# A change to a kernel

A Trainium2 kernel in raw Bass. Each change is traced through the code before it is run; then its result is given, and at the end why.

## The inputs

From the reference program:

~~~python
kernel_name = 'mk_decoder_postln_d1_seqx_r8_f45a67'
~~~

The reference program's inputs, by name, type and shape:

~~~text
x: float32 [64, 64, 128]
ctx_1024: float32 [64, 64, 128]
L0_attn_w_qc: float32 [128, 32]
L0_attn_w_qup: float32 [32, 512]
L0_attn_w_k: float32 [128, 64]
L0_attn_w_v: float32 [128, 64]
L0_attn_g_qnorm: float32 [64]
L0_attn_g_knorm: float32 [64]
L0_attn_w_gate: float32 [64, 3]
L0_attn_b_gate: float32 [3]
L0_attn_sink_logit: float32 [8]
L0_attn_w_out_group: float32 [2, 256, 64]
L0_attn_w_out: float32 [128, 128]
L0_xattn_Wq: float32 [128, 128]
L0_xattn_bq: float32 [128]
L0_xattn_Wk: float32 [128, 128]
L0_xattn_bk: float32 [128]
L0_xattn_Wv: float32 [128, 128]
L0_xattn_bv: float32 [128]
L0_xattn_Wo: float32 [128, 128]
L0_xattn_bo: float32 [128]
L0_ffn_norm_scale: float32 [128]
L0_ffn_gate_w: float32 [128, 8]
L0_ffn_gate_b: float32 [8]
L0_ffn_mlp1_w: float32 [8, 128, 512]
L0_ffn_mlp1_b: float32 [8, 512]
L0_ffn_mlp2_w: float32 [8, 256, 128]
L0_ffn_mlp2_b: float32 [8, 128]
~~~

## The kernel

This version passes the check below. Parts that the changes do not touch are left out, as marked.

~~~python
import math
import numpy as np
import concourse.bass as bass
from concourse import mybir
from concourse.alu_op_type import AluOpType as ALU
from contextlib import ExitStack
F32 = mybir.dt.float32
BF16 = mybir.dt.bfloat16
F32R = mybir.dt.float32r
U32 = mybir.dt.uint32
I32 = mybir.dt.int32
HIGH = 0xFFFFF000
ACT = mybir.ActivationFunctionType
AX = mybir.AxisListType
P = 128
T = 64
NEG = -1.0e30
CAP = 4096
# ... lines 19 to 25 stand in the diff
PART_PAIRS = tuple(n + 4 for t, n in PARTS)
PAIRS = sum(PART_PAIRS)
LISTS = (0, 8 * P * SPLIT + P)
DISP = 8 * CAP + 2 * P
SIGMA7 = 1.0 / (1.0 + math.exp(-1.702 * 7.0))
class Count:
    def __init__(self, eng, sem):
        self.eng, self.sem, self.n, self.shift = eng, sem, 0, None
    def add(self, ins):
        self.n += 1
        ins.then_inc(self.sem, 1)
        return self.n
    def upto(self, n):
        self.eng.wait_ge(self.sem, n if self.shift is None else self.shift + n)
    def settle(self):
        self.upto(self.n)
class Tile:
    def __init__(self, at, lag):
        i, u, unroll, tiles = at
        self.i, self.c, self.unroll = i, u - lag, unroll
        self.static = isinstance(i, int)
        self.t = i * unroll + self.c
        self.live = not self.static or 0 <= self.t < tiles
        self.u2, self.u4 = self.c % 2, self.c % 4
    def wait(self, eng, sem, per=1):
        eng.wait_ge(sem, (self.t + 1) * per)
    def free(self, eng, sem, ahead, per=1):
        if not self.static or self.t >= ahead:
            eng.wait_ge(sem, (self.t + 1 - ahead) * per)
    def ring(self, sems, back=0):
        return sems[(self.c - back) % len(sems)]
    def wait_ring(self, eng, sems, per, back=0):
        if not self.static or self.t >= back:
            n = len(sems)
            eng.wait_ge(self.ring(sems, back), (self.i * (self.unroll // n) + (self.c - back) // n + 1) * per)
def both(eng, own, cross, offset, tiles):
    at = lambda s: (s // 4, s % 4, 4, tiles)
# ... lines 63 to 66 left out
    for s in range(offset, offset + tiles + CROSS_LAG):
        if s < tiles + OWN_LAG:
# ... lines 69 to 71 left out
def woven(eng, own, cross, experts, tiles, pair_first):
    at = lambda s: (s // 4, s % 4, 4, tiles)
    slot = own(eng)
    for s in range(OFFSET):
        slot(at(s))
    next_slot, end = cross(eng)
    for s in range(OFFSET, OFFSET + WEAVE):
        if s < tiles + OWN_LAG:
            slot(at(s))
        next_slot(at(s - OFFSET))
    begin, pair, finish = experts(eng)
    begin()
    for n in range(PAIRS + 2):
        if pair_first:
            pair(n)
        if WEAVE + n < tiles + CROSS_LAG:
# ... lines 88 to 95 left out
def attention(nc, ctx, ps, x, xT, table, table64, table32, v_dram, x1, tiles, later, disp):
    H, D, W = 8, 64, 69
# ... lines 98 to 100 left out
    def sem(name):
        return ctx.enter_context(nc.semaphore("a_" + name))
    tab, tab64, tab32, Pm, mT, wc, PT, xt, r = columns(
        later.free_rows, 512 + TABLES["table"], TABLES["table64"], TABLES["table32"], 2 * H * D, 4 * P, 4 * P, 4 * P, 4 * P,
        2 * P)
    tab64, tab32 = tab64[0:D, :], tab32[0:32, :]
    qk, ta = columns(later.keys, 40 * D, 9 * 32)
    tb, KB, kd, qT, VB = columns(later.high, 9 * 32, 4 * W, 4 * D, 8 * P, 8 * P)
    sq, xTt = columns(later.shifted, 18 * (D + 1), 4 * P)
# ... lines 110 to 116 left out
    KB = KB.rearrange("p (b q w) -> p b q w", b=2, q=2)
    kd = kd.rearrange("p (b h d) -> p b h d", b=2, h=2)
    qT = qT.rearrange("p (b c n) -> p b c n", b=2, c=4)
    VB = VB.rearrange("p (b q n) -> p b q n", b=4, q=2)
    E = later.weights.rearrange("p (b h d) -> p b h d", b=4, h=H)
    wqkv = tab[:, 0:640]
    gq, gk, gqc, wgate, bg, snk, cos, sin, maskf, idf = columns(
        tab[:, 640:], D, D, 1, 3, 3, H, 32, 32, GW, P)
    wogT, wout = (v.rearrange("p (g f) -> p g f", g=2) for v in columns(tab64[:, :], 512, 2 * P))
    wqcT, wqup = columns(tab32[:, :], P, H * D)
    gg = sb("gg", [P, 2, D])
# ... lines 128 to 146 left out
    wt = sb("wt", [P, H, 3])
    pa = sb("pa", [P, 2, H])
    pc = sb("pc", [P, 2, H, 2])
    st = sb("st", [P, 6])
    mv = sb("mv", [P, 2, 2])
    ve = sb("ve", [P, 1])
    rs = sb("rs", [P, 2])
    xo = sb("xo", [P, 2, P])
    flat = ps[:, 0:2, :].rearrange("p a b -> p (a b)")
    ps_qk = flat[:, 0:9 * D].rearrange("p (h d) -> p h d", d=D)
    ps_qkv = flat[:, 0:10 * D].rearrange("p (h d) -> p h d", d=D)
    ps_y = ps[:, 1, 256:256 + P]
    ps_qT, ps_kT = ps[:, 2, :], ps[:, 3, 0:P]
    ps_S = ps[:, 4:6, 0:GW]
    ps_Sh = ps_S.rearrange("p a (h w) -> p a h w", w=W)
    ps_mx = ps[:, 4, 320:320 + H]
    ps_PT, ps_mT = ps[:, 6, :], ps[:, 7, :]
    loaded, factors_in = sem("loaded"), sem("factors_in")
    made = sem("made")
# ... lines 166 to 172 stand in the diff
    turned, qT_copied, kT_copied, k_means = sem("turned"), sem("qT_copied"), sem("kT_copied"), sem("k_means")
    scored, maxed, exped, args, small_exp = sem("scored"), sem("maxed"), sem("exped"), sem("args"), sem("small_exp")
# ... lines 175 to 180 stand in the diff
        if t + 7 < tiles:
            return rinv[:, (t + 7) % 4, 9:10], inv_rms, t + 8
        return rs[:, t % 2:t % 2 + 1], ln_rstd, t + 8 - tiles
    def sync(sp):
        sp.dma_start(tab32[:, :], table32).then_inc(factors_in, 16)
        loads = [(tab[:, 512:], table), (tab64[:, :], table64)]
        assert len(loads) == NLOAD
        for dst, src in loads:
            sp.dma_start(dst, src).then_inc(loaded, 16)
        def load(t):
            if t >= 4:
                sp.wait_ge(projected, t - 3)
            sp.dma_start(xTt[:, t % 4, :], xT[:, t * P:t * P + P]).then_inc(xT_in[t % 4], 16)
        load(0)
        load(1)
        def slot(at):
            a = Tile(at, 0)
            if a.t + 2 < tiles:
                load(a.t + 2)
            f = Tile(at, 5)
            if f.live:
                f.free(sp, y_added, 4)
                sp.dma_start(xt[:, f.u4, :], x[bass.ds(f.t * P, P), :]).then_inc(f.ring(x_in), 16)
            n = a.t - 18
            if a.live and 0 <= n < len(later.loads):
                if n == 0:
                    sp.wait_ge(later.cleared, 9)
# ... lines 208 to 217 left out
            b = Tile(at, 1)
            if b.live:
                b.wait(sp, kqv_copied)
                sp.dma_start(v_dram[bass.ds(b.t * P, P), :], qk[:, b.u4, 9, :]).then_inc(b.ring(v_kept), 16)
            e = Tile(at, 5)
            if e.live:
                e.wait_ring(sp, v_kept, 16)
                e.free(sp, summed, 4)
                for h in range(2):
                    sp.dma_start(VB[D * h:D * h + D, e.u4, :, D * h:D * h + D],
                                 v_dram[e.t * P:e.t * P + P, :].rearrange("(q k) d -> k q d", q=2)
                                 ).then_inc(e.ring(v_spread), 16)
            g = Tile(at, 10)
# ... lines 231 to 234 left out
    def tensor(pe):
# ... lines 236 to 245 left out
        def slot(at):
            a, d, e, h, k = (Tile(at, n) for n in (0, 3, 4, 7, 8))
# ... lines 248 to 255 left out
            if e.live:
                if e.t == 0:
                    pe.wait_ge(made, 1)
                e.wait(pe, qT_copied)
# ... lines 260 to 264 left out
                for c in range(4):
                    for g in range(2):
                        for q in range(2):
                            last = nc.tensor.matmul(
                                ps_Sh[D * q:D * q + D, g, c, :],
                                qT[D * g:D * g + D, e.u2, c, D * q:D * q + D],
                                KB[D * g:D * g + D, e.u2, q, :],
                                start=False, stop=True, skip_group_check=True)
                last.then_inc(scored, 1)
            if d.live:
                d.wait(pe, roped)
                d.wait(pe, k_normed)
                d.free(pe, qT_copied, 1)
                d.free(pe, kT_copied, 1)
                for c in range(4):
                    nc.tensor.transpose(ps_qT[:, c * P:(c + 1) * P],
                                        qk[:, d.u4, 2 * c:2 * c + 2, :].rearrange("p h d -> p (h d)"), idf[:, :])
                nc.tensor.transpose(ps_kT, kd[:, d.u2, :, :].rearrange("p h d -> p (h d)"),
                                    idf[:, :]).then_inc(turned, 1)
            if k.live:
                k.wait(pe, mT_copied)
                k.free(pe, y_added, 1)
                before = Tile(at, 1)
# ... lines 288 to 292 left out
            if a.live:
                a.wait_ring(pe, xT_in, 16)
                a.free(pe, squared, 1)
                if k.live:
                    k.wait(pe, y_added)
                nc.tensor.matmul(flat[:, 0:512], xTt[:, a.u4, :], wqkv[:, 0:512], start=True, stop=True)
                nc.tensor.matmul(flat[:, 512:640], xTt[:, a.u4, :], wqkv[:, 512:640],
# ... lines 300 to 302 left out
            if h.live:
# ... lines 304 to 308 left out
                for q in range(2):
                    last = nc.tensor.matmul(
                        ps_mT.rearrange("p (c t) -> p c t", c=4)[:, :, D * q:D * q + D],
                        VB[:, h.u4, q, :], PT[:, :, D * q:D * q + D], start=True, stop=True)
                last.then_inc(summed, 1)
        return slot
    def scalar(act):
        act.wait_ge(prods, 1)
        nc.scalar.activation(wqkv[:, 0:512], ps_qT, ACT.Copy).then_inc(weights_kept, 1)
        def slot(at):
            a, d, e, h = (Tile(at, n) for n in (0, 3, 4, 7))
# ... lines 320 to 324 left out
            if d.live:
                d.wait(act, turned)
                d.free(act, scored, 2)
                nc.scalar.activation(qT[:, d.u2, :, :].rearrange("p c t -> p (c t)"), ps_qT,
                                     ACT.Copy).then_inc(qT_copied, 1)
            if e.live:
# ... lines 331 to 333 left out
                for g in range(H):
                    last = nc.scalar.activation(E[:, e.u4, g, :], ps_Sh[:, g % 2, g // 2, 0:D], ACT.Exp,
                                                bias=nb[:, e.u2, g:g + 1], scale=rinv[:, e.u4, g:g + 1],
                                                accum_out=den[:, e.u2, g, 1:2])
                last.then_inc(exped, 1)
            if a.live:
                a.wait(act, projected)
                a.free(act, turned, 4)
                a.wait_ring(act, v_kept, 16, back=4)
                nc.scalar.activation(qk[:, a.u4, :, :], ps_qkv, ACT.Copy).then_inc(kqv_copied, 1)
                a.free(act, mean_sq, 2)
                nc.scalar.activation(sq[:, a.u2, :, 0:D], ps_qk, ACT.Square,
                                     scale=D ** -0.5).then_inc(squared, 1)
# ... lines 347 to 360 left out
    def gpsimd(pool):
# ... lines 362 to 368 left out
        G.memset(later.VB[:, :, :, :, :], 0.0).then_inc(later.cleared, 1)
        G.memset(later.halfneg[:, :], -0.5).then_inc(later.cleared, 1)
        G.memset(later.onesb[:, :], 1.0).then_inc(later.cleared, 1)
        G.memset(later.Bs[:, :], 0.0).then_inc(later.cleared, 1)
        G.memset(later.Braw[:, :], 0.0).then_inc(later.cleared, 1)
        G.memset(later.bo_raw[:, :], 0.0).then_inc(later.cleared, 1)
        G.memset(later.bo[:, :], 0.0).then_inc(later.cleared, 1)
        pool.wait_ge(later.cleared, 7)
        for g in range(2):
            G.memset(later.VB[T * g:T * g + T, :, :, :, 16 + g:17 + g], 1.0).then_inc(later.cleared, 1)
            pool.wait_ge(later.cleared, 8 + g)
# ... lines 380 to 382 left out
        def slot(at):
            b, e, f, k = (Tile(at, n) for n in (1, 4, 6, 8))
            if f.live:
                f.wait(pool, mixing)
                f.free(pool, P_turned, 2)
                c = n.add(G.tensor_tensor(
                    Pm[:, f.u2, :, :], E[:, f.u4, :, :],
                    pa[:, f.u2, :].unsqueeze(2).to_broadcast([P, H, D]), ALU.mult))
                n.upto(c)
                Pv = Pm[:, f.u2, :, :].rearrange("p h (n k) -> p (h n) k", n=2)
                G.tensor_tensor(
                    Pv, Pv, pc[:, f.u2, :, :].rearrange("p h n -> p (h n)").unsqueeze(2)
                    .to_broadcast([P, 2 * H, 32]), ALU.add).then_inc(mixed, 1)
            if b.live:
                b.wait(pool, kqv_copied)
                b.free(pool, roped, 1)
                q = qk[:, b.u4, 0:9, :]
                G.tensor_tensor(tb[:, :, :].rearrange("p h (w k) -> p h w k", w=2),
                                q[:, :, 0:32].rearrange("p h (w k) -> p h w k", w=2)[:, :, ::-1, :],
                                sin[:, :].rearrange("p (w k) -> p w k", w=2).unsqueeze(1).to_broadcast([P, 9, 2, 16]),
                                ALU.mult).then_inc(sined, 1)
            if e.live:
# ... lines 405 to 407 left out
                c = n.add(G.tensor_tensor(gl[:, :, :], s5[:, e.u2, :, 2:5],
                                          rinv[:, e.u4, 0:H].unsqueeze(2).to_broadcast([P, H, 3]), ALU.mult))
                n.upto(c)
                G.tensor_tensor(arg[:, e.u2, :, 4:7], nbg[:, :].unsqueeze(1).to_broadcast([P, H, 3]),
# ... lines 412 to 416 left out
            if b.live:
# ... lines 418 to 421 left out
                G.tensor_tensor(rinv[:, b.u4, 0:w], ms[:, b.u2, 0:w], halfneg[:, 0:w],
                                ALU.pow).then_inc(inv_rms, 1)
        return slot
    def vector(dve):
        n = Count(dve, dve_n)
        V = nc.vector
        n.add(V.memset(VB[:, :, :, :], 0.0))
        n.add(V.memset(sq[:, :, :, D:D + 1], 1e-6))
# ... lines 430 to 433 left out
        for h in range(2):
            n.add(V.scalar_tensor_tensor(gg[:, h, :], gq[:, :], D ** -0.5, gk[:, :], ALU.mult, ALU.mult))
        n.add(V.tensor_scalar(wg[:, :], wgate[:, :], gqc[:, 0:1], None, ALU.mult))
        n.settle()
        n.add(V.tensor_copy(KB[:, :, :, 66:69].rearrange("p b q w -> p (b q) w"),
                            wg[:, :].unsqueeze(1).to_broadcast([P, 4, 3])))
        n.settle()
        dve.sem_inc(made, 1)
        def slot(at):
            b, c, d, e, f, k, l = (Tile(at, m) for m in (1, 2, 3, 4, 5, 8, 9))
            if e.live:
                e.wait(dve, scored)
                n_max = n.add(V.tensor_reduce(ps_mx.rearrange("p (h a) -> p a h", a=2),
                                              ps_Sh[:, :, :, 0:D], AX.X, ALU.max))
                e.free(dve, gate_args, 2)
                V.tensor_copy(s5[:, e.u2, :, :].rearrange("p (h a) w -> p a h w", a=2),
                              ps_Sh[:, :, :, D:W]).then_inc(scores_kept, 1)
# ... lines 451 to 453 left out
                V.scalar_tensor_tensor(nb[:, e.u2, :], ps_mx, -1.0, rinv[:, e.u4, 0:H], ALU.mult,
                                       ALU.mult).then_inc(maxed, 1)
            if k.live:
                k.wait(dve, y_done)
                k.wait_ring(dve, x_in, 16)
                k.free(dve, x1_done, 2)
                V.tensor_tensor(r[:, k.u2, :], ps_y, xt[:, k.u4, :], ALU.add).then_inc(y_added, 1)
# ... lines 461 to 464 left out
            if k.live:
                k.wait(dve, y_added)
# ... lines 467 to 470 left out
            if d.live:
                d.wait(dve, turned)
                d.free(dve, scored, 2)
                V.tensor_copy(KB[:, d.u2, :, 0:D],
                              ps_kT.rearrange("p (b k) -> p b k", b=2)).then_inc(kT_copied, 1)
                d.wait(dve, kT_copied)
                V.tensor_reduce(KB[:, d.u2, :, 64:66],
                                KB[:, d.u2, :, 0:D].rearrange("p b (n k) -> p b n k", n=2),
# ... lines 479 to 493 left out
            if e.live:
                e.wait(dve, scores_kept)
                n_un = n.add(V.scalar_tensor_tensor(
                    u3[:, :, 0:2], s5[:, e.u2, :, 0:2], 1.0 / 32,
                    rinv[:, e.u4, 0:H].unsqueeze(2).to_broadcast([P, H, 2]), ALU.mult, ALU.mult))
            if b.live:
                b.wait(dve, kqv_copied)
                b.free(dve, roped, 1)
                q = qk[:, b.u4, 0:9, :]
                n_ta = n.add(V.tensor_tensor(ta[:, :, :], q[:, :, 0:32],
                                             cos[:, :].unsqueeze(1).to_broadcast([P, 9, 32]), ALU.mult))
# ... lines 505 to 510 left out
            if c.live:
# ... lines 512 to 514 left out
                V.scalar_tensor_tensor(kd[:, c.u2, :, :], qk[:, c.u4, 8:9, :].to_broadcast([P, 2, D]),
                                       rinv[:, c.u4, 8:9], gg[:, :, :], ALU.mult,
                                       ALU.mult).then_inc(k_normed, 1)
            if e.live:
                n.upto(n_mc)
                n_arg = n.add(V.tensor_tensor(arg[:, e.u2, :, 0:3], u3[:, :, :],
                                              mc[:, :].unsqueeze(2).to_broadcast([P, H, 3]), ALU.subtract))
# ... lines 522 to 528 left out
            if f.live:
# ... lines 530 to 540 left out
                n.add(V.scalar_tensor_tensor(dd[:, :, :], gs[:, :].unsqueeze(2).to_broadcast([P, H, 3]), 1e-6,
# ... lines 542 to 547 left out
                V.scalar_tensor_tensor(pc[:, f.u2, :, :], ex[:, f.u2, :, 0:2], 1.0 / 32,
                                       wt[:, :, 0:1].to_broadcast([P, H, 2]),
# ... lines 550 to 552 left out
class Later:
# ... lines 554 to 558 left out
    def __init__(self, nc, ctx, ap):
        E, I = 8, 256
        def sb(name, shape, dt=F32):
            return ctx.enter_context(nc.sbuf_tensor("l_" + name, shape, dt))
        def sem(name):
            return ctx.enter_context(nc.semaphore("l_" + name))
        self.table = sb("table", [P, self.WIDTH])
        (self.idf, self.wq, self.wk, self.wv, self.wo, self.hm, self.bo_col, self.bqc, self.bkc, self.bvc, self.ns, self.ns_next, self.first, self.gw, self.gb,
# ... lines 567 to 590 left out
        self.W0 = (self.blk[:, :, :].rearrange("p b d -> p (b d)")[:, 0:4 * 2 * I].rearrange("p (e n) -> p e n", e=4),
                   self.work[:, :, :])
        self.sel = sb("sel", [72, E, P], BF16)
        self.onesb = sb("onesb", [P, P], BF16)
        self.halfneg = sb("halfneg", [P, 4])
        self.loaded, self.cleared, self.pattern_made, self.filled = (
            sem(k) for k in ("loaded", "cleared", "pattern_made", "filled"))
        self.W1_high, self.W1_low = sem("W1_high"), sem("W1_low")
        self.all_filled = 16 * (self.FILLS + 1)
        self.table_made = sem("table_made")
        self.entries = sb("entries", [1, 2, 2, self.NB], I32)
        self.scattered = [sem(f"scattered{i}") for i in range(2)]
        self.B_made = sem("B_made")
        self.y_ready = sem("y_ready")
        part = -(-self.WIDTH // 4)
        self.loads = [(self.bo_raw[r:r + 1, :], ap["bo"].rearrange("(a d) -> a d", a=1)) for r in (0, 32, 64)]
        self.loads += [(self.table[:, c:min(c + part, self.WIDTH)], ap["later_table"][:, c:min(c + part, self.WIDTH)]) for c in range(0, self.WIDTH, part)]
        self.loads += [(self.W1[:, e:e + 2, :], ap["w1"][:, e:e + 2, :]) for e in range(0, E, 2)]
        self.loads += [(self.W0[i], ap["w1_first"][:, 4 * i:4 * i + 4, :]) for i in range(2)]
# ... lines 610 to 616 stand in the diff
    last_of = {t + n - 1: i for i, (t, n) in enumerate(BATCHES)}
    batch_of = {t + j: i for i, (t, n) in enumerate(BATCHES) for j in range(n)}
    firsts = sum(t < SPLIT for t, n in BATCHES)
    part_of = lambda B: 0 if B < firsts else 1
# ... lines 621 to 627 stand in the diff
    def sb(name, shape, dt=F32):
        return ctx.enter_context(nc.sbuf_tensor("x_" + name, shape, dt))
    def sem(name):
        return ctx.enter_context(nc.semaphore("x_" + name))
    wq, wk, wv, wo, idf, hm = later.wq, later.wk, later.wv, later.wo, later.idf, later.hm
    bqc, bkc, bvc, VB, Braw = later.bqc, later.bkc, later.bvc, later.VB, later.Braw
    bo_raw, bo = later.bo_raw, later.bo
    bo_part, bo_rest = sb("bo_part", [72, 2, P], BF16), sb("bo_rest", [72, 2, P])
    W1c = sb("W1c", [P, 2, 512])
    Brest = sb("Brest", [72, 2, P])
    Bpart = sb("Bpart", [72, 2, P], BF16)
    gates, gw, ones, woT = sb("gates", [P, 8]), sb("gw", [P, 8]), sb("ones", [P, P]), sb("woT", [P, P])
    upper = sb("upper", [P, P], BF16)
    R = later.R
    lg = sb("lg", [P, 2, 8, 8])
    eq = sb("eq", [P, 8, 8])
    eqr = sb("eqr", [P, 8, 8])
    l2 = sb("l2", [P, 8, 8])
    m1, m2, r1, r2 = (sb(k, [P, 8]) for k in ("m1", "m2", "r1", "r2"))
# ... lines 647 to 663 left out
    wv2 = wv.rearrange("p (c g d) -> p c g d", g=2, d=D)
# ... lines 665 to 667 left out
    kT = sb("kT", [P, 4, P])
    qT = sb("qT", [P, 6, P])
    KB = later.keys.rearrange("p (b q c k) -> p b q c k", b=3, q=2, c=8)
    mx = sb("mx", [P, H])
    sh = later.shifted[:, 0:2 * H * T].rearrange("p (b h k) -> p b h k", b=2, h=H)
    E = later.weights.rearrange("p (b h k) -> p b h k", b=2, h=H)
    PT = sb("PT", [P, 8, P])
    rz = sb("rz", [P, H])
    o_ = sb("o", [P, 2, P])
    oT = sb("oT", [P, 2, P])
    xb = sb("xb", [P, 8, GATED])
    r = sb("r", [P, 2, GATED])
    st = sb("st", [P, 6])
    mv = sb("mv", [P, 2, 2])
    ve = sb("ve", [P, 2, 2])
    ps_x, ps_oT, ps_y = ps[:, 0, 0:P], ps[:, 0, P:2 * P], ps[:, 0, 2 * P:2 * P + GATED]
    ps_oT_late, ps_y_late = ps[:, 7, 0:P], ps[:, 7, 512 - GATED:512]
    ps_q, ps_k = ps[:, 2, 0:P], ps[:, 2, P:2 * P]
    ps_v = ps[:, 2, 2 * P:3 * P].rearrange("p (b f) -> p b f", b=2)
    ps_S = ps[:, 3:5, :].rearrange("p a (h k) -> p (a h) k", k=T)
    ps_PT = ps[:, 5:7, :].rearrange("p a (c t) -> p (a c) t", t=P)
    ps_O = ps[:, 7, 0:256].rearrange("p (c n) -> p c n", n=32)
    ps_gates, ps_woT, ps_cnt = ps[:, 1, 0:16], ps[:, 1, P:2 * P], ps[:, 7, 336:344]
    ps_rank = ps[:, 7, 272:336].rearrange("p (j e) -> p j e", e=8)
    bo_made, prepared, W0_scaled, W1_less, W1_cut, B_part, B_rest = (
        sem(k) for k in ("bo_made", "prepared", "W0_scaled", "W1_less", "W1_cut", "B_part", "B_rest"))
# ... lines 694 to 701 stand in the diff
    table_made, tallied, tally_read = later.table_made, sem("tallied"), sem("tally_read")
    x_turned, x1T_ready, projected, q_ready, k_ready, v_projected, v_ready = (
        sem(n) for n in ("x_turned", "x1T_ready", "projected", "q_ready", "k_ready", "v_projected", "v_ready"))
    scored, shifted, exped = sem("scored"), sem("shifted"), sem("exped")
    P_turned, PT_ready, summed, normed = sem("P_turned"), sem("PT_ready"), sem("summed"), sem("normed")
    o_turned, oT_ready, y_done, y_added = (sem(n) for n in ("o_turned", "oT_ready", "y_done", "y_added"))
    ln_var, ln_rstd = sem("ln_var"), sem("ln_rstd")
    dve_n = sem("dve_n")
    scattered = later.scattered
    def W0(e):
        return later.W0[e // 4][:, e % 4, :]
    def step_of(at):
        return at[0] * U + at[1]
    def turned_place(at):
        return ps_oT if step_of(at) < WEAVE else ps_oT_late
    def output_place(at):
        return ps_y if step_of(at) < WEAVE else ps_y_late
    def fourth(sems, t):
        return sems[t % 4], 16 * (t // 4 + 1)
    def send_row(pool, row):
        t, k_ = row // 2, row % 2
        B = batch_of[t]
        j = t - BATCHES[B][0]
        if row == 0:
            pool.wait_ge(later.pattern_made, 4)
        pool.wait_ge(placed, B + 1)
# ... lines 728 to 735 stand in the diff
    def bank_read(pe, n):
        if n == 2:
            pe.wait_ge(rank_read, sum(t + 15 < WEAVE + 2 for t in last_of))
            pe.wait_ge(oT_ready, tiles)
            pe.wait_ge(y_added, tiles - 1)
        if n == 3:
            pe.wait_ge(y_added, tiles)
        if n > 2 and WEAVE + n - 16 in last_of:
            pe.wait_ge(rank_read, last_of[WEAVE + n - 16] + 1)
        if n == tiles + 17 - WEAVE:
            pe.wait_ge(tally_read, 2)
# ... lines 747 to 769 stand in the diff
            if h.live:
                h.free(sp, y_added, 8)
                sp.dma_start(xb[:, h.t % 8, 0:P], x1[h.t * P:h.t * P + P, :]).then_inc(xb_in[h.t % 8], 16)
        return slot, lambda: None
    def tensor(pe):
        pe.wait_ge(later.loaded, later.all_loaded)
        pe.wait_ge(later.cleared, 9)
        def slot(at):
            a, b, w, d, f, h, k, z = (Tile(at, n) for n in (0, 1, 4, 5, 7, 9, 10, 15))
            if k.live:
                if k.t == 0:
                    pe.wait_ge(bo_made, 7)
                    pe.wait_ge(prepared, 3)
                k.wait(pe, oT_ready)
                k.free(pe, y_added, 1)
                if step_of(at) == WEAVE:
                    pe.wait_ge(normed, tiles)
                if step_of(at) > WEAVE + 1:
                    pe.wait_ge(later.y_ready, step_of(at) - WEAVE - 1)
                ps_y = output_place(at)
                before = Tile(at, 1)
                if before.live:
                    before.wait(pe, x1T_ready)
                nc.tensor.matmul(ps_y[:, 0:P], later.onesb[0:72, :], bo[:, :], start=True, stop=False,
                                 skip_group_check=True)
                nc.tensor.matmul(ps_y[:, P:GATED], x1T[:, k.t % 12, :], gw[:, :], start=False, stop=False,
                                 skip_group_check=True)
                nc.tensor.matmul(ps_y, oT[:, k.u2, :], wo[:, :], start=False, stop=True,
                                 skip_group_check=True).then_inc(y_done, 1)
            if f.live:
                f.wait(pe, exped)
                f.free(pe, PT_ready, 1)
                for c in range(8):
                    last = nc.tensor.transpose(ps_PT[:, c, :],
                                               E[:, f.u2, 2 * c:2 * c + 2, :].rearrange("p h k -> p (h k)"),
                                               idf[:, :])
                last.then_inc(P_turned, 1)
# ... lines 807 to 813 stand in the diff
                    for q in range(2):
                        last = nc.tensor.matmul(
                            ps_S[T * q:T * q + T, 8 * g:8 * g + 8, :].rearrange("p h k -> p (h k)"),
                            qT[s, d.t % 6, T * q:T * q + T],
                            KB[s, d.t % 3, q, :, :].rearrange("p h k -> p (h k)"), start=True, stop=True)
                last.then_inc(scored, 1)
            if a.live:
                pe.wait_ge(*fourth(xa_in, a.t))
                a.free(pe, x1T_ready, 1)
            if h.live:
                h.wait(pe, normed)
                h.free(pe, oT_ready, 1)
            if k.live:
                k.wait(pe, y_added)
            if a.live:
                nc.tensor.transpose(ps_x, xa[:, a.u4, :], idf[:, :]).then_inc(x_turned, 1)
            if h.live:
                nc.tensor.transpose(turned_place(at), o_[:, h.u2, :], idf[:, :]).then_inc(o_turned, 1)
            if b.live:
                b.wait(pe, x1T_ready)
                pe.wait_ge(*fourth(ct_in, b.t))
                b.free(pe, q_ready, 1)
                b.free(pe, k_ready, 1)
            if w.live:
                w.free(pe, v_ready, 1)
                for q in range(2):
                    for g in range(2):
                        last = nc.tensor.matmul(ps_v[T * g:T * g + T, q, :], ct[:, w.t % 8, T * q:T * q + T],
                                                wv2[:, :, g, :], start=True, stop=True)
                last.then_inc(v_projected, 1)
            if b.live:
# ... lines 845 to 854 stand in the diff
                pe.wait_ge(prepared, 2)
                nc.tensor.matmul(ps_gates[:, 0:8], woT[:, :], gw[:, :], start=True, stop=True)
                nc.tensor.matmul(ps_gates[:, 8:16], ones[:, :], gw[:, :], start=True, stop=True).then_inc(gate_sums, 1)
            before = Tile(at, 8)
            if before.live:
                before.wait(pe, normed)
            if step_of(at) == TALLY + 1:
                pe.wait_ge(tally_read, 1)
            if z.t - 1 in last_of:
                pe.wait_ge(rank_read, last_of[z.t - 1] + 1)
            if z.t in last_of:
                B = last_of[z.t]
                size = BATCHES[B][1]
                if step_of(at) > WEAVE + 1:
                    pe.wait_ge(later.y_ready, step_of(at) - WEAVE - 1)
                pe.wait_ge(chosen, B + 1)
                pe.wait_ge(counted, B + 1)
                nc.tensor.matmul(ps_rank[:, 0:size, :], upper[:, :], ohs[:, B % 2, 0:size, :], start=True, stop=False,
                                 skip_group_check=True)
                last = nc.tensor.matmul(ps_rank[:, 0:size, :], ones32[:, :],
                                        cum[:, B + part_of(B), :].unsqueeze(1).to_broadcast([P, size, 8]), start=False,
                                        stop=False, skip_group_check=True)
                for i in range(size - 1):
                    last = nc.tensor.matmul(ps_rank[:, i + 1:size, :], later.onesb[:, :],
                                            ohs[:, B % 2, i, :].unsqueeze(1).to_broadcast([P, size - 1 - i, 8]),
# ... lines 880 to 886 left out
            if f.live:
                f.wait(pe, PT_ready)
                f.wait(pe, v_ready)
                for c in range(8):
                    for q in range(2):
                        last = nc.tensor.matmul(ps_O[T * q:T * q + T, c, :], PT[:, c, T * q:T * q + T],
                                                VB[:, f.u4, q, c, :], start=True, stop=True)
# ... lines 894 to 900 left out
    def scalar(act):
        def slot(at):
            a, b, v, e, f, h, w, z = (Tile(at, n) for n in (0, 1, 4, 6, 7, 9, 1, 14))
# ... lines 904 to 908 left out
            if e.live:
                e.wait(act, shifted)
                e.free(act, P_turned, 2)
                nc.scalar.activation(E[:, e.u2, :, :], sh[:, e.u2, :, :], ACT.Exp,
                                     scale=D ** -0.5).then_inc(exped, 1)
            if f.live:
                f.wait(act, P_turned)
                f.free(act, summed, 1)
                nc.scalar.activation(PT[:, :, :], ps_PT, ACT.Copy).then_inc(PT_ready, 1)
            if a.live:
                a.wait(act, x_turned)
                if h.live:
                    h.wait(act, o_turned)
                a.free(act, y_done, 12)
                nc.scalar.activation(x1T[:, a.t % 12, :], ps_x, ACT.Copy).then_inc(x1T_ready, 1)
            if h.live:
                h.wait(act, o_turned)
                h.free(act, y_done, 2)
                nc.scalar.activation(oT[:, h.u2, :], turned_place(at), ACT.Identity, bias=bvc[:, :]).then_inc(oT_ready, 1)
            if b.live:
# ... lines 929 to 936 stand in the diff
                v.wait(act, v_projected)
                v.free(act, summed, 4)
                for g in range(2):
                    s = slice(T * g, T * g + T)
                    last = nc.scalar.activation(
                        VB[s, v.u4, :, :, D * g:D * g + D],
                        ps_v[s, :, :].rearrange("p b (c d) -> p b c d", d=D),
                        ACT.Copy)
                last.then_inc(v_ready, 1)
            for i, source in enumerate((bo_raw[:, :], bo_rest[:, 0, :], bo_rest[:, 1, :])):
                if w.t == 2 + 2 * i:
                    if i > 0:
                        act.wait_ge(bo_made, 3 * i)
                    nc.scalar.activation(bo[32 * i:32 * i + 1, :], source[32 * i:32 * i + 1, :],
                                         ACT.Copy).then_inc(bo_made, 1)
                    if i < 2:
                        nc.scalar.activation(bo_part[:, i, :], source, ACT.Copy).then_inc(bo_made, 1)
            if w.t in weights_at:
                e_ = weights_at[w.t]
# ... lines 956 to 968 left out
            if w.t == 21:
                nc.scalar.activation(later.sel[:, :, :], later.pick[0:72, :].unsqueeze(2).to_broadcast([72, 8, P]),
# ... lines 971 to 973 left out
                nc.scalar.activation(later.Bs[64:72, :], Brest[64:72, 1, :], ACT.Copy).then_inc(later.B_made, 1)
        act.wait_ge(later.loaded, later.all_loaded)
        act.wait_ge(later.cleared, 9)
        return slot, lambda: None
    def gpsimd(pool):
        G = nc.gpsimd
        pool.wait_ge(later.loaded, later.all_loaded)
        pool.wait_ge(later.filled, later.all_filled)
        def slot(at):
            c, k, w = (Tile(at, n) for n in (3, 10, 4))
            if k.live:
                k.wait(pool, ln_var)
                if k.t == 0:
                    G.memset(R[:, :, :, ONE:ONE + 1], 1.0).then_inc(later.pattern_made, 1)
                    G.iota(R[:, :, :, PLACE:PLACE + 1].rearrange("p t k o -> p t (k o)").bitcast(I32), [[1, tiles], [CAP, 2]],
                           base=0, channel_multiplier=32).then_inc(later.pattern_made, 1)
                G.tensor_tensor(later.rs[:, k.t, :], ve[:, k.u2, :], later.halfneg[:, 0:2],
                                ALU.pow).then_inc(ln_rstd, 1)
            if c.live:
# ... lines 993 to 1001 stand in the diff
                pool.wait_ge(W1_cut, e + 1)
                G.tensor_tensor(later.W1l[:, e, :], later.W1[:, e, :], W1c[:, e % 2, :],
                                ALU.subtract).then_inc(later.W1_low, 1)
            for row in scatter_at[step_of(at)]:
                send_row(pool, row)
        return slot, lambda: None
    def vector(dve):
        n = later.count = Count(dve, dve_n)
        mark = [0]
        V = nc.vector
        dve.wait_ge(later.loaded, later.all_loaded)
        dve.wait_ge(later.filled, later.all_filled)
        def slot(at):
            d, g, k, l, w, v, z, y = (Tile(at, m) for m in (5, 8, 10, 11, 1, 2, 12, 16))
            phase = -1
            for i in range(4):
                if z.t - i in last_of:
                    phase, B = i, last_of[z.t - i]
                    size = BATCHES[B][1]
# ... lines 1021 to 1023 left out
            bc = lambda ap: ap[:, 0:size].unsqueeze(2).to_broadcast([P, size, 8])
            if phase >= 0:
                rb = later.rt[:, :].unsqueeze(1).to_broadcast([P, size, 8])
# ... lines 1027 to 1035 left out
            if rank:
# ... lines 1037 to 1039 left out
                V.tensor_tensor(Rk[:, 0:ysize, :], ps_rank[:, 0:ysize, :],
                                later.eoff[part_of(yB)].unsqueeze(1).to_broadcast([P, ysize, 8]),
                                ALU.add).then_inc(rank_read, 1)
            if g.live:
                n.upto(n_rz)
                g.free(dve, o_turned, 2)
                V.tensor_tensor(o_[:, g.u2, :].rearrange("p (h d) -> p h d", d=D).rearrange("p (c h) d -> p c h d", h=2),
                                ps_O[:, :, 0:16].rearrange("p c (h d) -> p c h d", d=D),
                                rz[:, :].rearrange("p (c h) -> p c h", h=2).unsqueeze(3).to_broadcast([P, 8, 2, D]),
                                ALU.mult).then_inc(normed, 1)
            if k.live:
# ... lines 1051 to 1053 left out
                V.tensor_tensor(r[:, k.u2, :], output_place(at), xb[:, k.t % 8, :], ALU.add).then_inc(y_added, 1)
            if d.live:
                d.wait(dve, scored)
                n_mx = n.add(V.tensor_reduce(mx[:, :], ps_S, AX.X, ALU.max))
            if k.live:
                k.wait(dve, y_added)
# ... lines 1060 to 1072 left out
            if rank:
                dve.wait_ge(rank_read, yB + 1)
                n_M = n.add(V.tensor_tensor(M[:, :, 0:ysize, :], oh[:, yB % 2, :, 0:ysize, :],
                                            Rk[:, 0:ysize, :].unsqueeze(1).to_broadcast([P, 2, ysize, 8]), ALU.mult))
            if d.live:
                n.upto(n_mx)
                d.free(dve, exped, 2)
                V.tensor_tensor(sh[:, d.u2, :, :], ps_S, mx[:, :].unsqueeze(2).to_broadcast([P, H, T]),
# ... lines 1081 to 1118 left out
            if l.live:
                l.wait(dve, ln_rstd)
                lB = batch_of[l.t]
                V.scalar_tensor_tensor(lg[:, lB % 2, l.t - BATCHES[lB][0], :], r[:, l.u2, P:GATED],
                                       later.rs[:, l.t, 1:2], later.gb[:, :], ALU.mult, ALU.add).then_inc(lg_kept, 1)
                V.tensor_scalar(R[:, l.t, :, 0:P], r[:, l.u2, 0:P].unsqueeze(1).to_broadcast([P, 2, P]),
                                mv[:, l.u2, 0:1], later.rs[:, l.t, 1:2], ALU.subtract,
                                ALU.mult).then_inc(row_ready, 1)
            if phase == 0:
                n.upto(mark[0])
                mark[0] = n.add(V.tensor_reduce(v_(r1), eqrB, AX.X, ALU.max))
            if phase == 1:
                n.upto(mark[0])
                V.tensor_tensor(v_(df), v_(m2), v_(m1), ALU.subtract).then_inc(gap, 1)
                mark[0] = n.add(V.tensor_tensor(eqB, l2B, bc(m2), ALU.is_equal))
            if phase == 2:
                n.upto(mark[0])
                V.tensor_tensor(ohsB, oh0, oh1, ALU.add).then_inc(chosen, 1)
            if phase == 3:
                dve.wait_ge(chosen, B + 1)
                mark[0] = n.add(V.tensor_reduce(cred[:, :], ohsB.rearrange("p j e -> p e j"), AX.X, ALU.add))
# ... lines 1140 to 1149 stand in the diff
                n.add(V.memset(ones32[:, :], 1.0))
                n.settle()
                V.memset(cum[:, :, :], 0.0).then_inc(counted, 1)
                n.add(V.memset(ones[:, :], 1.0))
            if w.t == 4:
                n.settle()
                V.tensor_scalar(gates[:, :], later.gw[:, :], later.ns[:, :], None, ALU.mult).then_inc(prepared, 1)
            if w.t == 6:
                dve.wait_ge(gate_sums, 1)
                n.add(V.tensor_copy(woT[:, :], ps_woT))
                n.add(V.tensor_scalar(ones[:, :], ones[:, :], later.bo_col[:, :], None, ALU.mult))
                n.settle()
                V.scalar_tensor_tensor(gw[:, :], ps_gates[:, 0:8], -1.0 / P, gates[:, :], ALU.mult,
                                       ALU.add).then_inc(prepared, 1)
            if w.t == 8:
                dve.wait_ge(gate_sums, 2)
                n.add(V.tensor_copy(xb[:, :, P:GATED], ps_gates[:, 8:16].unsqueeze(1).to_broadcast([P, 8, 8])))
                n.settle()
                V.tensor_copy(wo[:, P:GATED], ps_gates[:, 0:8]).then_inc(prepared, 1)
# ... lines 1169 to 1199 left out
        def table(part, phase_):
# ... lines 1201 to 1211 left out
            if phase_ == 3:
                n.add(V.tensor_tensor(past[:, :, :], cend[0:1, :].unsqueeze(1).to_broadcast([1, NB, 8]),
                                      later.blocks[0:1, :].unsqueeze(2).to_broadcast([1, NB, 8]), ALU.is_le))
                n.settle()
                n.add(V.tensor_tensor(wm[:, :, :], past[:, :, :], wr[0:1, :].unsqueeze(1).to_broadcast([1, NB, 8]), ALU.mult))
# ... lines 1217 to 1225 left out
        def double(part):
            t = slice(PARTS[part][0], PARTS[part][0] + PARTS[part][1])
# ... lines 1228 to 1231 left out
        later.double = double
        return slot, lambda: None
    return sync, tensor, scalar, gpsimd, vector, late, send_row
def experts(nc, ctx, ps, disp, Y, out, tiles, later, late, send_row):
    E, I = 8, 256
# ... lines 1237 to 1244 left out
    def sem(name):
        return ctx.enter_context(nc.semaphore("m_" + name))
# ... lines 1247 to 1273 left out
        sem(k) for k in ("t_turned", "t_cut", "t_high", "t_low", "up", "gated", "multiplied", "h_ready",
                         "h_turned", "hT_ready", "down"))
# ... lines 1276 to 1279 left out
        sem(k) for k in ("doubled", "totalled", "ln_var", "ln_rstd", "shifted", "out_done"))
# ... lines 1281 to 1285 left out
        at = b - 2 * PA * part_of(p)
# ... lines 1287 to 1296 left out
    def tiles_of(g):
        return slice(G * g, G * g + G)
# ... lines 1299 to 1514 left out
    def vector(dve):
        n = later.count
        V = nc.vector
# ... lines 1518 to 1556 left out
        def sums(p):
            for at, step in ((SHIFT, shift), (ADD + 2, variance), (ADD + 1, statistics), (ADD, add)):
                if p - at in range(0, 3 * early, 3):
                    step((p - at) // 3)
# ... lines 1561 to 1596 left out
def build(nc, ap, out):
    rows = ap["x"].shape[0]
    tiles = rows // P
# ... lines 1600 to 1602 left out
    v_dram, x1 = scratch("v_dram", (rows, T)), scratch("x1_dram", (rows, P))
    disp = scratch("disp_dram", (DISP, ROW))
    Y = scratch("y_dram", (TRASH, P))
    with ExitStack() as ctx:
        later = Later(nc, ctx, ap)
        ps = ctx.enter_context(nc.psum_tensor("ps", [P, 8, 512], F32))
# ... lines 1609 to 1614 left out
        def _(sp):
            both(sp, own[0], first[0], OFFSET - 3, tiles)
# ... lines 1617 to 1624 left out
        def _(pool):
            both(pool, own[3], first[3], OFFSET, tiles)
# ... lines 1627 to 1630 left out
def rope_tables():
    half = 16
    inv = (np.float32(1.0) / np.float32(10000.0) ** (np.arange(half, dtype=np.float32) * np.float32(2.0) / np.float32(32))).astype(np.float32)
    ang = np.arange(T, dtype=np.float32)[:, None] * inv[None, :]
    c, s = np.cos(ang).astype(np.float32), np.sin(ang).astype(np.float32)
    return np.tile(np.concatenate([c, c], 1), (2, 1)), np.tile(np.concatenate([-s, s], 1), (2, 1))
def mask_table():
    q = np.arange(P)[:, None] % T
    k = np.arange(T)[None, :]
# ... lines 1640 to 1651 left out
def kernel(**inputs):
# ... lines 1653 to 1663 left out
    arrays = {
        "x": x, "xT": x.T, "ctxT": g["ctx_1024"].reshape(-1, P).T,
# ... lines 1666 to 1668 left out
        "table64": np.concatenate([
            *a("w_out_group").transpose(0, 2, 1), *a("w_out").reshape(2, T, P)], 1),
        "table32": np.concatenate([a("w_qc").T, a("w_qup")], 1),
# ... lines 1672 to 1692 left out
~~~

## The check

Each version is built for the chip and then run in the instruction-level simulator with its race detector on. The run must end, and the outputs must be finite and agree with the reference within bounds. A version can fail by a data race, a semaphore race, a deadlock, NaN or inf, wrong values, a read of memory that it has not written, or a refusal by the build. The simulator fills memory that was never written with NaN and refuses most reads of bytes that still belong to an earlier tile.

## Change 1, to the kernel above

~~~diff
--- before.py
+++ after.py
@@ -19,7 +19,7 @@
 TRASH = 2 * CAP
 ONE, PLACE, WEIGHT, ROW = P, P + 1, P + 2, P + 3
 SPLIT = 16
-OWN_LAG, CROSS_LAG, OFFSET = 10, 28, 34
+OWN_LAG, CROSS_LAG, OFFSET = 10, 28, 33
 WEAVE = 39
 GATED = P + 8
 PARTS = ((0, SPLIT), (SPLIT, CAP // P - SPLIT))
@@ -166,7 +166,7 @@
     prods, weights_kept = sem("prods"), sem("weights_kept")
     stored = [sem(f"stored{i}") for i in range(2)]
     x_in, xT_in, v_spread, v_kept = ([sem(f"{k}{i}") for i in range(4)] for k in ("x_in", "xT_in", "v_spread", "v_kept"))
-    later.x_in, later.xT_in, later.v_kept = x_in, xT_in, v_kept
+    later.x_in = x_in
     sined, scores_kept, gate_args = sem("sined"), sem("scores_kept"), sem("gate_args")
     projected, kqv_copied, squared = sem("projected"), sem("kqv_copied"), sem("squared")
     roped, mean_sq, inv_rms, k_normed = sem("roped"), sem("mean_sq"), sem("inv_rms"), sem("k_normed")
@@ -175,6 +175,7 @@
     mixing, mixed, P_turned, PT_copied = sem("mixing"), sem("mixed"), sem("P_turned"), sem("PT_copied")
     summed, mT_copied, y_done, y_added = sem("summed"), sem("mT_copied"), sem("y_done"), sem("y_added")
     ln_var, ln_rstd, x1_done = sem("ln_var"), sem("ln_rstd"), sem("x1_done")
+    later.qT_copied, later.rows_added = qT_copied, y_added
     dve_n, pool_n = sem("dve_n"), sem("pool_n")
     NLOAD = 2
     def rstd(t):
@@ -610,7 +611,7 @@
         self.all_loaded = 16 * len(self.loads)
 def cross_attention(nc, ctx, ps, x1, x1_stored, ctxT, biases, disp, tiles, later):
     H, D, T = 16, 8, 64
-    U, LAG, SPREAD = 4, CROSS_LAG, 5
+    U, LAG = 4, CROSS_LAG
     TALLY = tiles - 1
     weights_at = {8 + 2 * e: e for e in range(8)}
     BATCHES = tuple((t, 4) for t in range(0, tiles, 4))
@@ -621,7 +622,7 @@
     scatter_at, sent = {}, 0
     for step in range(tiles + LAG):
         placed_rows = 2 * sum(n for t, n in BATCHES if step >= t + n + 16)
-        some = min(placed_rows - sent, 2 if step < tiles + 4 else 1) if step < tiles + 10 else 0
+        some = min(placed_rows - sent, 2 if 26 <= step < tiles + 7 else 1) if step < tiles + 10 else 0
         scatter_at[step] = range(sent, sent + some)
         sent += some
     late = range(sent, 2 * tiles)
@@ -694,8 +695,7 @@
     B_in = sem("B_in")
     xa_in, ct_in = ([sem(f"{k}{i}") for i in range(4)] for k in ("xa_in", "ct_in"))
     xb_in, xb_base = [sem(f"xb_in{i}") for i in range(4)] + later.x_in, [0] * 4 + [16 * tiles // 4] * 4
-    k_spread, HALF = sem("k_spread"), 4
-    keys_in = later.xT_in[0:3]
+    k_spread = sem("k_spread")
     row_ready, gate_sums, lg_kept = (sem(k) for k in ("row_ready", "gate_sums", "lg_kept"))
     gap, gap_exp, chosen, counted, ranked, rank_read, placed = (
         sem(k) for k in ("gap", "gap_exp", "chosen", "counted", "ranked", "rank_read", "placed"))
@@ -728,8 +728,6 @@
         nc.gpsimd.indirect_dma_start(
             out=disp[:, :], out_offset=bass.IndirectOffsetOnAxis(ap=pos[:, B, k_, j:j + 1], axis=0),
             in_=R[:, t, k_, :], in_offset=None).then_inc(scattered[part_of(B)], 16)
-    def keys_landed(t):
-        return keys_in[t % 3], 16 * tiles // 4 + 16 * 2 * (8 - HALF) * (t // 3 + 1)
     def bank_free(pe):
         pe.wait_ge(y_added, WEAVE - 10)
         pe.wait_ge(oT_ready, WEAVE - 9)
@@ -747,23 +745,13 @@
     later.bank_read, later.bank_free = bank_read, bank_free
     def sync(sp):
         def slot(at):
-            a, h, v = (Tile(at, n) for n in (0, 9, SPREAD))
+            a, h = (Tile(at, n) for n in (0, 9))
             if a.live:
                 a.wait_ring(sp, x1_stored, 16)
                 a.free(sp, x_turned, 4)
                 sp.dma_start(xa[:, a.u4, :], x1[a.t * P:a.t * P + P, :]).then_inc(xa_in[a.u4], 16)
                 a.free(sp, v_projected, 8)
                 sp.dma_start(ct[:, a.t % 8, :], ctxT[:, a.t * P:a.t * P + P]).then_inc(ct_in[a.u4], 16)
-            if v.live:
-                if v.t == 0:
-                    sp.wait_ge(later.cleared, 10)
-                v.wait(sp, k_ready)
-                v.free(sp, scored, 3)
-                for g in range(2):
-                    for c in range(HALF, 8):
-                        s = slice(T * g + D * c, T * g + D * c + D)
-                        sp.dma_start(KB[s, v.t % 3, :, c, :], kT[s, v.u4, :].rearrange("p (b k) -> p b k", b=2)
-                                     ).then_inc(keys_in[v.t % 3], 16)
             if a.static and a.t == 6:
                 for r_ in (0, 32, 64):
                     sp.dma_start(Braw[r_:r_ + 8, :], biases).then_inc(B_in, 16)
@@ -807,7 +795,6 @@
             if d.live:
                 d.wait(pe, q_ready)
                 d.wait(pe, k_spread)
-                pe.wait_ge(*keys_landed(d.t))
                 d.free(pe, shifted, 1)
                 for g in range(2):
                     s = slice(T * g, T * g + T)
@@ -845,10 +832,13 @@
                 before = Tile(at, 5)
                 if before.live:
                     before.wait(pe, v_ready)
+                if b.t == 0:
+                    pe.wait_ge(later.qT_copied, tiles)
                 nc.tensor.matmul(ps_q, wq[:, :], x1T[:, b.t % 12, :], start=True, stop=True)
                 nc.tensor.matmul(ps_k, wk[:, :], ct[:, b.t % 8, :], start=True, stop=True).then_inc(projected, 1)
             if step_of(at) == 6:
                 pe.wait_ge(prepared, 1)
+                pe.wait_ge(later.rows_added, tiles)
                 nc.tensor.transpose(ps_woT, wo[:, 0:P], idf[:, :])
                 nc.tensor.matmul(ps_gates[:, 0:8], ones[:, :], gates[:, :], start=True, stop=True).then_inc(gate_sums, 1)
             if step_of(at) == 8:
@@ -929,8 +919,6 @@
                 b.wait(act, projected)
                 b.free(act, scored, 6)
                 b.free(act, k_spread, 4)
-                if b.t >= 4:
-                    act.wait_ge(*keys_landed(b.t - 4))
                 nc.scalar.activation(kT[:, b.u4, :], ps_k, ACT.Identity, bias=bkc[:, :]).then_inc(k_ready, 1)
                 nc.scalar.activation(qT[:, b.t % 6, :], ps_q, ACT.Identity, bias=bqc[:, :]).then_inc(q_ready, 1)
             if v.live:
@@ -993,9 +981,9 @@
                 c.wait(pool, k_ready)
                 c.free(pool, scored, 3)
                 G.tensor_tensor(
-                    KB[:, c.t % 3, :, 0:HALF, :],
-                    kT[:, c.u4, :].rearrange("p (b k) -> p b k", b=2).unsqueeze(2).to_broadcast([P, 2, HALF, T]),
-                    hm[:, 0:HALF].unsqueeze(1).unsqueeze(3).to_broadcast([P, 2, HALF, T]),
+                    KB[:, c.t % 3, :, :, :],
+                    kT[:, c.u4, :].rearrange("p (b k) -> p b k", b=2).unsqueeze(2).to_broadcast([P, 2, 8, T]),
+                    hm[:, :].unsqueeze(1).unsqueeze(3).to_broadcast([P, 2, 8, T]),
                     ALU.mult).then_inc(k_spread, 1)
             if w.t in weights_at:
                 e = weights_at[w.t]
@@ -1140,10 +1128,6 @@
                 n.upto(mark[0])
                 c_ = B + part_of(B)
                 V.tensor_tensor(cum[:, c_ + 1, :], cum[:, c_, :], cred[:, :], ALU.add).then_inc(counted, 1)
-            if w.t == 0:
-                for v_kept in later.v_kept:
-                    dve.wait_ge(v_kept, 16 * tiles // 4)
-                V.memset(KB[:, :, :, HALF:8, :], 0.0).then_inc(later.cleared, 1)
             if w.t == 1:
                 n.add(V.tensor_copy(upper[:, :], later.upper[:, :]))
                 n.add(V.memset(one8[:, :], 1.0))
~~~

### Trace

1. Hunks in order.
 - `OFFSET` 34 to 33: cross step j now runs beside own slot 33+j, and on sync beside 30+j.
 - `later.xT_in` and `later.v_kept` are dropped. `later.qT_copied` and `later.rows_added` are added.
 - `SPREAD`, `HALF`, `keys_in` and `keys_landed` go. Scatter pacing becomes two rows for steps 26 to `tiles + 6`, otherwise one up to step `tiles + 9`.
 - The sync DMAs into `KB` for heads 4 to 7 go, with their waits on `cleared` 10, `k_ready` and `scored`.
 - tensor loses the `keys_landed` wait. It gains a `qT_copied` wait before the first `ps_q` matmul (bank 2) and a `rows_added` wait before `ps_woT` (bank 1).
 - scalar loses its `keys_landed` wait before rewriting `kT`.
 - gpsimd writes all eight heads of `KB`.
 - vector loses the memset of `KB` heads 4 to 7 and its four `v_kept` waits.

2. Sizes: `CAP // P` is 32 tiles. Own slots run s = 0 to 41. Cross tile 0 is transposed at s = 33, projected at s = 34, spread by gpsimd at s = 36 and scored at s = 38.

3. Scatter: `range(sent, sent + some)` is capped by `placed_rows - sent`, and the remainder goes to `late`. No row is sent before placement or twice. The users of `late` are left out.

4. Bank 0: does `ps_x` at s = 33 hit a read of `flat` by scalar? The last `squared` is tile 31, scalar s = 31. In own slot 33 tensor does `e.wait(pe, qT_copied)` for tile 29, which scalar increments at s = 32, after that Square on its strict FIFO. That count stands behind the read.

5. Bank 2: `ps_q` at s = 34 follows the own transposes of tile 31 (lag 3, s = 34). `pe.wait_ge(later.qT_copied, tiles)` needs 32, reached by scalar in own slot 34 before its cross slot. The read of `ps_qT` is closed and no cycle arises, since scalar's cross step 0 needs only `x_turned` from s = 33.

6. Bank 1: step 6 is s = 39. The last own `ps_y` is tile 31 at lag 8, also s = 39. `rows_added` 32 comes from vector's own slot 39, whereas vector's `gate_sums` wait is at its cross step 7, s = 40. That closes both the conflict and the hang.

7. `KB` contents: gpsimd now multiplies `kT` by `hm[:, :]` for all eight heads, so the zero rows that the memset supplied come from the mask. Shapes are [P, 2, 8, 64] on each side, provided `hm` has eight columns; its declaration is left out. gpsimd touches SBUF only. Removing scalar's `keys_landed` wait is sound because `b.free(act, k_spread, 4)` now covers the only spreading reader of `kT`.

8. E: cross `E` slot 0 overlays own slots 0 and 1 (tiles 28 and 29), whose gpsimd reads are at s = 34 and 35, before `k_spread` 1 at s = 36. Cross slot 1 overlays own slots 2 and 3; `k_spread` 2 follows the read of tile 31 in gpsimd slot 37. The chain `k_spread`, `scored`, `shifted`, `exped` carries the order.

9. Who else uses the bytes of `KB`? `KB = later.keys.rearrange(... b=3, q=2, c=8)` is 3 x 1024 floats. Attention carves `qk, ta = columns(later.keys, 40 * D, 9 * 32)`, so `qk` is floats 0 to 2559, 640 per ring slot, and head 9 (v) of ring slot u sits at 640u + 576 to 640u + 639. Sync reads it with `sp.dma_start(v_dram[...], qk[:, b.u4, 9, :]).then_inc(b.ring(v_kept), 16)`. The last reads are:
 - tile 28: floats 576 to 639, in `KB` slot 0;
 - tile 29: floats 1216 to 1279, in slot 1;
 - tile 30: floats 1856 to 1919, in slot 1;
 - tile 31: floats 2496 to 2559, in slot 2.

10. Before the change, what ordered these? Heads 0 to 3 of slot 1 were 1024 to 1279 and 1536 to 1791, missing tile 30. Those of slot 2 were 2048 to 2303 and 2560 to 2815, missing tile 31. The uncovered regions were first written by the memset, behind `dve.wait_ge(v_kept, 16 * tiles // 4)`. Tiles 28 and 29 lay under tensor's own h slots at s = 35 and 36, before their projections. The removed wait therefore guarded heads 4 to 7.

11. After the change, cross tile 1 makes gpsimd write 1024 to 2047 at s = 37. Does anything show that the DMA of tile 30 has finished? Its direct wait is on k_ready 2, from scalar at s = 35, from tensor's projection at s = 35. Tensor's own h slot (lag 7) is then tile 28, so at best `v_spread` for tile 28 has been seen. `qT_copied` says that tensor finished with `qk` heads 0 to 7, and nothing of head 9.

12. gpsimd's own waits at s = 37: `f.wait(pool, mixing)` for tile 31 concerns the softmax mixture; its producer is partly left out but stands at vector lag 5. `P_turned` there reaches tile 29. A hidden line may wait on `ln_var` at k (lag 8), that is tile 29. Scalar's `a.wait_ring(act, v_kept, 16, back=4)` ends with tile 27.

13. Sync itself waits for `v_kept` of tile 30 at its own slot 35. What it issues later, such as `xa` of cross tile 5, is not among the inputs of cross tile 1, whose loads were issued at sync slot 31. The Trainium skill's DMA page says that ordering comes from the completion semaphore and that queue position is no substitute, so those loads landing prove nothing of the v store.

14. Cross tile 2 repeats it: gpsimd writes 2048 to 3071 at s = 38, the projection is at s = 36 behind h tile 29, and tile 31's v store reads 2496 to 2559. The `ta` part, 2560 to 2847, was consumed before `roped` of tile 31 and is covered through `turned` and `qT_copied`.

15. Weighing: bank reuse, key masking and the two new waits hold. The finding is the v store's read of `qk` head 9 (tiles 30 and 31) against the gpsimd write of `KB`, left with no printed semaphore path once the `v_kept` waits went. In time the store is issued several slots earlier, so values would probably be right. The forecast is a data race report, with some doubt because tensor and gpsimd lines are left out.

Verdict before the run: it fails with a data race (chance of passing: 36 in 100).

### Result

The version passed the check. It also gave the right result on a Trainium2 chip.

## Why change 1 passed

A near version failed with a data race:

~~~text
PsumBankConflict: PSUM bank conflict (core 0): PE WRITE(ps) and the earlier DVE READ(ps) both use PSUM bank 1, partitions 0-31, and nothing orders them: the earlier instruction is DVE instruction #909 and engine PE is only synchronized with DVE instructions through #908.
Prior Instruction I-15301 : DVE TensorTensor wait:S[a_x1_done]>=30 out=[dt.float32@l_R_set+7955:[[8384, 128], [1, 128]]] in=[dt.float32@ps_set+768:[[4096, 128], [1, 128]], dt.float32@l_R_set+7699:[[8384, 128], [1, 128]]] op=AluOpType.add  update:S[a_y_added]++1
[cut]
~~~

From that version to this one:

~~~diff
--- before.py
+++ after.py
@@ -172,9 +172,9 @@
     roped, mean_sq, inv_rms, k_normed = sem("roped"), sem("mean_sq"), sem("inv_rms"), sem("k_normed")
     turned, qT_copied, kT_copied, k_means = sem("turned"), sem("qT_copied"), sem("kT_copied"), sem("k_means")
-    later.qT_copied = qT_copied
     scored, maxed, exped, args, small_exp = sem("scored"), sem("maxed"), sem("exped"), sem("args"), sem("small_exp")
     mixing, mixed, P_turned, PT_copied = sem("mixing"), sem("mixed"), sem("P_turned"), sem("PT_copied")
     summed, mT_copied, y_done, y_added = sem("summed"), sem("mT_copied"), sem("y_done"), sem("y_added")
     ln_var, ln_rstd, x1_done = sem("ln_var"), sem("ln_rstd"), sem("x1_done")
+    later.qT_copied, later.rows_added = qT_copied, y_added
     dve_n, pool_n = sem("dve_n"), sem("pool_n")
     NLOAD = 2
@@ -839,4 +839,5 @@
             if step_of(at) == 6:
                 pe.wait_ge(prepared, 1)
+                pe.wait_ge(later.rows_added, tiles)
                 nc.tensor.transpose(ps_woT, wo[:, 0:P], idf[:, :])
                 nc.tensor.matmul(ps_gates[:, 0:8], ones[:, :], gates[:, :], start=True, stop=True).then_inc(gate_sums, 1)
~~~

The place nearest to breaking is PSUM bank 1 at cross step 6. With `OFFSET` 33 that is s = 39, where the own phase also handles `ps_y` of tile 31. Vector adds it in own slot 39, but `prepared` 1 comes from its cross step 5, s = 38, so that wait cannot cover the read. `pe.wait_ge(later.rows_added, tiles)` does: it needs `y_added` 32.

The near version lacked that line. Its message names a DVE add that reads from `ps_set+768`, bank 1, and waits for `a_x1_done` 30, hence tile 31. PE knew DVE only through #908, and the add is #909. The PE write is not named; it is likely the `ps_woT` transpose. The message supplies the rule: two engines on one bank and partitions need an order.

The v stores hold too. Tile 30's is issued in sync slot 31 and `ct` of cross tile 1 beside it; tile 31's pairs with cross tile 2 in slot 32. `pe.wait_ge(*fourth(ct_in, b.t))` precedes the projection, `k_ready` and the `KB` write. The DMA page states that a later completion guarantees the earlier descriptor on that engine and queue has finished reading; both copies span 128 partitions, hence 16 engines. That the checker uses this order is likely, not shown.

The trace in hindsight. The forecast was wrong. Step 13 went wrong: "those loads landing prove nothing of the v store". It used the rule for a DMA that reads what an earlier one writes. Here the earlier DMA only has to finish reading `qk`, and the same page grants exactly that. The printed issue order would have shown it: `b = Tile(at, 1)` stores tile 30 in sync slot 31, and cross step 1, beside that slot, loads `ct` of tile 1, assuming own precedes cross as in the printed `woven`.

Step 10 also needs care. Its cover by tensor's h slots fits the old offset: at 33, cross tiles 0 and 1 are projected at s = 34 and 35, with h at tiles 27 and 28, so the h slots before those projections do not cover tiles 28 and 29. Step 11 looks only at `v_spread` and passes over the `ct_in` wait before the same projection, and step 14 repeats the error for tile 31. Step 15's missing path therefore exists through `ct_in`. Step 6 closed bank 1 correctly.

To carry over. When a removed wait guarded an SBUF buffer that a DMA reads, check whether a later DMA on the same queue and engines is awaited before the overwrite: its completion proves the earlier read finished. When two phases are shifted against each other, recheck each PSUM bank they share at the new step.
